# A change to a kernel

A Trainium2 kernel in raw Bass. Each change is traced through the code before it is run; then its result is given, and at the end why.

## The inputs

From the reference program:

~~~python
kernel_name = 'mk_rec_standalone_d1_rec_r8_6c65bb'
~~~

The reference program's inputs, by name, type and shape:

~~~text
r_dense_x: float32 [512, 13]
r_cat_idx: int32 [512, 26]
L0_rec_emb_table: float32 [26, 12500, 128]
L0_rec_Wd1: float32 [13, 512]
L0_rec_bd1: float32 [512]
L0_rec_Wd2: float32 [512, 256]
L0_rec_bd2: float32 [256]
L0_rec_Wdf: float32 [256, 128]
L0_rec_bdf: float32 [128]
L0_rec_Wt1: float32 [479, 1024]
L0_rec_bt1: float32 [1024]
L0_rec_Wt2: float32 [1024, 1024]
L0_rec_bt2: float32 [1024]
L0_rec_Wt3: float32 [1024, 512]
L0_rec_bt3: float32 [512]
L0_rec_Wt4: float32 [512, 256]
L0_rec_bt4: float32 [256]
L0_rec_Wo: float32 [256, 1]
L0_rec_bo: float32 [1]
~~~

## The kernel

This version passes the check below. Lines that stand in the diff are not repeated here, as marked.

~~~python
import concourse.bass as bass
from concourse import mybir
from contextlib import ExitStack
F32 = mybir.dt.float32
F32R = mybir.dt.float32r
I32 = mybir.dt.int32
U32 = mybir.dt.uint32
ALU = mybir.AluOpType
ACT = mybir.ActivationFunctionType
P = 128
N_CAT, N_CONT, E, VOCAB = 26, 13, 128, 12500
BATCH = 512
TILES = BATCH // P
BOT = [N_CONT, 512, 256, E]
NZ = N_CAT + 1
HALF = NZ // 2
PAIRS = NZ * HALF
PAIR_CHUNKS = 3
IC = NZ // PAIR_CHUNKS
PC = IC * HALF
TOP = [PAIRS + E, 1024, 1024, 512, 256]
M1, M2, M3 = (n // P for n in TOP[1:4])
# ... lines 23 to 31 stand in the diff
ACT_ZT, DVE_ZT = 5, 3
# ... lines 33 to 45 stand in the diff
for _name, _n in (("bd1", 4), ("bd2", 2), ("bdf", 1), ("bt1", M1), ("bo", 1)):
    COLS[_name] = _at
    _at += _n
N_SMALL = _at
ROW2, ROW3, ROW4, ROWO = 0, TOP[2], TOP[2] + TOP[3], TOP[2] + TOP[3] + TOP[4]
N_ROWS = ROWO + TOP[4]
def at_least(engine, sem, n):
    if n > 0:
        engine.wait_ge(sem, n)
def build(nc, x_t, cat_idx, emb, small, rows_in, wd1, wd2, wdf, wt1, wt2, wt3, wt4, out):
    ctx = ExitStack()
    with ctx:
        def sb(name, shape, dt=F32, where=ctx):
            return where.enter_context(nc.sbuf_tensor(name, shape, dt))
        def pb(name, shape, dt=F32):
            return ctx.enter_context(nc.psum_tensor(name, shape, dt))
        def sem(name):
            return ctx.enter_context(nc.semaphore(name))
        w1 = sb("w1", [P, PAIR_CHUNKS, TOP[1]])
        w2h = sb("w2h", [P, M1, TOP[2]], F32R)
        w3h = sb("w3h", [P, M2, TOP[3]], F32R)
        with ExitStack() as whole:
            w2 = sb("w2", [P, M1, TOP[2]], where=whole)
            w3 = sb("w3", [P, M2, TOP[3]], where=whole)
        w2l = sb("w2l", [P, M1, TOP[2]], F32R)
        w3l = sb("w3l", [P, M2, TOP[3]], F32R)
        w4 = sb("w4", [P, M3, TOP[4]])
        sm = sb("sm", [P, N_SMALL])
# ... lines 74 to 80 stand in the diff
        pre = sb("pre", [P, TILES, M1, P])
        ident = sb("ident", [P, P])
        row_of = sb("row_of", [P, TILES, N_CAT], I32)
# ... lines 84 to 104 stand in the diff
        a2l = sb("a2l", [P, M2, P], F32R)
        xc = act[:, 0, :][0:N_CONT, :]
        wd1_sb = a3[:].rearrange("p a b -> p (a b)")[0:N_CONT, :]
        flat_pre = pre[:].rearrange("p t m b -> p (t m b)")
        h1 = flat_pre[:, 0:4 * BATCH].rearrange("p (m b) -> p m b", m=4)
        h2 = flat_pre[:, 4 * BATCH:6 * BATCH].rearrange("p (m b) -> p m b", m=2)
        tp = pb("tp", [P, 2, 512])
        gp = pb("gp", [P, 4, 512])
        mp = pb("mp", [P, 2, 512])
        idx_in = sem("idx_in")
        bottom_in = sem("bottom_in")
        small_in = sem("small_in")
        wd2_in = sem("wd2_in")
        w1d_in = sem("w1d_in")
        w1_in = [sem(f"w1_in{c}") for c in range(PAIR_CHUNKS)]
        w4_in = sem("w4_in")
        rows_sem = sem("rows_sem")
        w_in = [sem(f"w_in{n}") for n in range(SPLIT_LOADS)]
        base_made = sem("base_made")
        ident_made = sem("ident_made")
        zeroed = sem("zeroed")
        idx_step = sem("idx_step")
        gathered = [[sem(f"gathered{p}_{g}") for g in range(NG)] for p in range(2)]
        bot_ready = sem("bot_ready")
        bot_out = sem("bot_out")
        pre_ready = sem("pre_ready")
        pre_out = sem("pre_out")
        w_hi = sem("w_hi")
        w_lo = sem("w_lo")
        ft_ready = sem("ft_ready")
# ... lines 135 to 142 stand in the diff
        pairs_ready = sem("pairs_ready")
        xt_ready = sem("xt_ready")
        l1_ready = sem("l1_ready")
        l1_out = sem("l1_out")
        a1_hi = sem("a1_hi")
        a1_lo = sem("a1_lo")
        l2_ready = sem("l2_ready")
        a2_hi = sem("a2_hi")
        a2_lo = sem("a2_lo")
        l3_ready = sem("l3_ready")
        raw_ready = sem("raw_ready")
        turned = sem("turned")
        a3_ready = sem("a3_ready")
# ... lines 156 to 176 stand in the diff
            return zt[:, :, :, f0:f0 + nf].rearrange(order)
# ... lines 178 to 186 stand in the diff
            k = 2 * (n - M1)
            return [w[:, k:k + 2, :].rearrange("p k n -> p (k n)") for w in (w3, w3h, w3l)]
        block = ctx.enter_context(nc.Block())
        @block.sync
        def _(sp):
            sp.dma_start(idx[:], cat_idx.rearrange("(t p) c -> p t c", p=P)).then_inc(idx_in, 16)
            sp.dma_start(wd1_sb[:], wd1).then_inc(bottom_in, 16)
            sp.dma_start(xc[:], x_t).then_inc(bottom_in, 16)
            sp.dma_start(sm[:], small).then_inc(small_in, 16)
            sp.dma_start(wd2_sb[:], wd2.rearrange("(k p) n -> p k n", p=P)).then_inc(wd2_in, 16)
            sp.wait_ge(idx_step, 4)
            sp.dma_start(wdf_sb[:], wdf.rearrange("(k p) n -> p k n", p=P)).then_inc(wd2_in, 16)
            def load_to_split(n):
                dst = split_weights(n)[0]
                if n < M1:
                    src = wt2[n * P:(n + 1) * P, :]
                else:
                    k = 2 * (n - M1)
                    src = wt3[k * P:(k + 2) * P, :].rearrange("(k p) n -> p k n", p=P)
                    dst = dst.rearrange("p (k n) -> p k n", k=2)
                sp.dma_start(dst, src).then_inc(w_in[n], 16)
            load_to_split(0)
            sp.dma_start(w1d[:], wt1[PAIRS:PAIRS + E, :]).then_inc(w1d_in, 16)
            for n in range(1, M1):
                if n >= 3:
                    sp.wait_ge(w_in[n - 2], 16)
                load_to_split(n)
            for c in range(PAIR_CHUNKS):
                if c < 2:
                    sp.wait_ge(w_in[M1 - 2 + c], 16)
                else:
                    sp.wait_ge(w1_in[0], 16)
                sp.dma_start(w1[0:PC, c, :], wt1[c * PC:(c + 1) * PC, :]).then_inc(w1_in[c], 16)
            for n in range(M1, SPLIT_LOADS):
                sp.wait_ge(w1_in[2] if n < M1 + 2 else w_in[n - 2], 16)
# ... lines 222 to 231 stand in the diff
            pool.memset(ident[:], 0.0).then_inc(ident_made, 1)
            pool.wait_ge(ident_made, 1)
            pool.affine_select(out=ident[:], in_=ident[:], compare_op=ALU.not_equal, fill=1.0, base=0,
                               pattern=[[-1, P]], channel_multiplier=1).then_inc(ident_made, 1)
            pool.wait_ge(idx_step, 4)
            for t in range(TILES):
                for f in range(N_CAT):
                    n = N_CAT * t + f
                    if n >= RING:
                        before, was = divmod(n - RING, N_CAT)
                        pool.wait_ge(ft_ready, NG * before + was // ZG + 1)
                    pool.indirect_dma_start(
                        out=rows[:, n % RING, :], out_offset=None, in_=emb.rearrange("c v e -> (c v) e"),
                        in_offset=bass.IndirectOffsetOnAxis(ap=row_of[:, t, f:f + 1].bitcast(U32), axis=0),
                    ).then_inc(gathered[t % 2][f // ZG], 16)
        @block.tensor
        def _(pe):
            def bottom():
                pe.wait_ge(bottom_in, 32)
                n = 0
                for m in range(4):
                    at_least(pe, bot_out, n - 1)
                    pe.matmul(mp[:, n % 2, :], wd1_sb[:, m * P:(m + 1) * P], xc[:], start=True, stop=True).then_inc(bot_ready, 1)
                    n += 1
                pe.wait_ge(wd2_in, 32)
                for m in range(2):
                    at_least(pe, bot_out, n - 1)
                    for k in range(4):
                        if m == 0:
                            pe.wait_ge(bot_out, k + 1)
                        last = pe.matmul(mp[:, n % 2, :], wd2_sb[:, k, m * P:(m + 1) * P], h1[:, k, :], start=(k == 0), stop=(k == 3))
                    last.then_inc(bot_ready, 1)
                    n += 1
                for k in range(2):
                    pe.wait_ge(bot_out, 4 + k + 1)
                    last = pe.matmul(mp[:, n % 2, :], wdf_sb[:, k, :], h2[:, k, :], start=(k == 0), stop=(k == 1))
                last.then_inc(bot_ready, 1)
            def dense_products(m):
                if m == 0:
                    pe.wait_ge(bot_out, 7)
                elif m >= 2:
                    pe.wait_ge(pre_out, m - 1)
                pe.matmul(mp[:, (m + 1) % 2, :], w1d[:, m * P:(m + 1) * P], dense_t[:], start=True, stop=True).then_inc(pre_ready, 1)
# ... lines 275 to 304 stand in the diff
                    if c == 0:
                        pe.wait_ge(xp_act, t + 1)
# ... lines 307 to 313 stand in the diff
                    for g in FEATURES_1[t].get(m, ()):
                        transpose_features(t + 1, g)
                    if m == 0:
                        pe.wait_ge(xt_ready, t + 1)
                    for k in range(PAIR_CHUNKS):
                        last = pe.matmul(tp[:, m // 4, (m % 4) * P:(m % 4 + 1) * P], w1[0:PC, k, m * P:(m + 1) * P], xt[0:PC, k, :],
# ... lines 320 to 329 stand in the diff
                    pe.wait_ge(w_lo, M1)
                at_least(pe, z4_ready, t)
                for n in range(PRODUCTS_2):
                    for g in FEATURES_2[t].get(n, ()):
                        transpose_features(t + 1, g)
                    if n == TURN_2:
                        turn(t, 0)
                    h, k, part = n // (3 * M1), n % (3 * M1) // 3, n % 3
                    cols = slice(h * HALF2, (h + 1) * HALF2)
                    if h == 0 and k % 4 == 0 and part == 0:
                        pe.wait_ge(a1_hi, 2 * t + k // 4 + 1)
                    if h == 0 and k % 4 == 0 and part == 2:
                        pe.wait_ge(a1_lo, 2 * t + k // 4 + 1)
                    a, w = ((a1h, w2h), (a1h, w2l), (a1l, w2h))[part]
                    last = pe.matmul(mp[:, h, :], a[:, k, :], w[:, k, cols], start=(k == 0 and part == 0), stop=(k == M1 - 1 and part == 2))
                    if k == M1 - 1 and part == 2:
                        last.then_inc(l2_ready, 1)
# ... lines 347 to 357 stand in the diff
                        pe.wait_ge(a2_hi, 2 * t + k // 4 + 1)
                    if k % 4 == 0 and part == 2:
# ... lines 360 to 370 stand in the diff
                for k in range(M3):
                    if t < TILES - 1 and k == 0:
                        pe.wait_ge(a3_ready, t + 1)
                    if t == TILES - 1 and k % 2 == 0:
                        pe.wait_ge(a3_ready, t + 1 + k // 2)
                    last = pe.matmul(mp[:, 1, 0:TOP[4]], a3[:, k, :], w4[:, k, :], start=(k == 0), stop=(k == M3 - 1))
                last.then_inc(l4_ready, 1)
            bottom()
            pe.wait_ge(ident_made, 2)
            for g in range(2):
                transpose_features(0, g)
            pe.wait_ge(w1d_in, 16)
            for m in range(4):
                dense_products(m)
            transpose_features(0, 2)
            for m in range(4, M1):
# ... lines 387 to 394 stand in the diff
            pe.wait_ge(pre_out, M1)
# ... lines 396 to 409 stand in the diff
            layer_3(t)
            for h in range(2):
                pe.wait_ge(raw_ready, 3 * t + 2 + h + 1)
                for c in range(2):
# ... lines 414 to 419 stand in the diff
                weights, high, _ = split_weights(n)
                sc.wait_ge(w_in[n], 16)
                sc.copy(high, weights).then_inc(w_hi, 1)
            def bottom_out(n):
                name, m, dst = (("bd1", n, h1[:, n, :]) if n < 4 else ("bd2", n - 4, h2[:, n - 4, :]) if n < 6 else ("bdf", 0, dense_t[:]))
                sc.wait_ge(bot_ready, n + 1)
                sc.activation(dst, mp[:, n % 2, :], ACT.Relu, bias=bias(name, m)).then_inc(bot_out, 1)
            def dense_products_out(m):
                sc.wait_ge(pre_ready, m + 1)
                sc.activation(pre[:, :, m, :], mp[:, (m + 1) % 2, :].rearrange("p (t b) -> p t b", t=TILES), ACT.Identity,
                              bias=bias("bt1", m)).then_inc(pre_out, 1)
            def features(t, g):
                sc.wait_ge(ft_ready, NG * t + g + 1)
                sc.copy(zt_features(g), transposed(g)).then_inc(zt_act, 1)
                if g == 0:
                    if t == 0:
# ... lines 436 to 453 stand in the diff
            def layer_2_hi(t, h):
                sc.wait_ge(turned, 3 * t + h + 1)
# ... lines 456 to 465 stand in the diff
            for n in range(4):
                bottom_out(n)
            split_hi(0)
            split_hi(1)
            bottom_out(4)
            split_hi(2)
            split_hi(3)
            bottom_out(5)
            split_hi(4)
            bottom_out(6)
            sc.wait_ge(zeroed, 2)
            features(0, 0)
            for m in range(4):
                dense_products_out(m)
            features(0, 2)
            for m in range(4, M1):
                dense_products_out(m)
                if m % 2:
# ... lines 484 to 494 stand in the diff
            for t in range(TILES - 1):
                for m in range(M1):
# ... lines 497 to 534 stand in the diff
            ve.tensor_scalar(idx_clip[:], idx[:], float(-VOCAB), float(VOCAB - 1), ALU.max, ALU.min).then_inc(idx_step, 1)
            ve.wait_ge(idx_step, 1)
            ve.tensor_scalar(idx_neg[:], idx_clip[:], 0.0, float(VOCAB), ALU.is_lt, ALU.mult).then_inc(idx_step, 1)
            ve.wait_ge(idx_step, 2)
            ve.tensor_tensor(idx[:], idx_clip[:], idx_neg[:], ALU.add).then_inc(idx_step, 1)
# ... lines 540 to 547 stand in the diff
                ve.tensor_tensor(low, weights, high.bitcast(F32), ALU.subtract).then_inc(w_lo, 1)
# ... lines 549 to 566 stand in the diff
                ve.wait_ge(l1_ready, 2 * t + h + 1)
                ve.tensor_tensor(act[:, h, :], tp[:, h, :], pre[:, t, 4 * h:4 * h + 4, :].rearrange("p m b -> p (m b)"), ALU.add).then_inc(l1_out, 1)
            def layer_1_lo(t, h):
                ve.wait_ge(a1_hi, 2 * t + h + 1)
                ve.scalar_tensor_tensor(out=a1l[:, 4 * h:4 * h + 4, :].rearrange("p m b -> p (m b)"), in0=act[:, h, :], scalar=0.0,
                                        in1=a1h[:, 4 * h:4 * h + 4, :].rearrange("p m b -> p (m b)").bitcast(F32),
                                        op0=ALU.max, op1=ALU.subtract).then_inc(a1_lo, 1)
            def layer_2_sum(t, h):
                ve.wait_ge(l2_ready, 2 * t + h + 1)
                ve.tensor_tensor(raw[:, h, :], mp[:, h, :], bc[:, ROW2 + h * HALF2:ROW2 + (h + 1) * HALF2], ALU.add).then_inc(raw_ready, 1)
            def layer_2_lo(t, h):
                ve.wait_ge(a2_hi, 2 * t + h + 1)
                ve.scalar_tensor_tensor(out=a2l[:, 4 * h:4 * h + 4, :].rearrange("p m b -> p (m b)"), in0=tp[:, h, :], scalar=0.0,
                                        in1=a2h[:, 4 * h:4 * h + 4, :].rearrange("p m b -> p (m b)").bitcast(F32),
                                        op0=ALU.max, op1=ALU.subtract).then_inc(a2_lo, 1)
            def layer_3_sum(t):
                ve.wait_ge(l3_ready, t + 1)
                ve.tensor_tensor(raw[:, 0, :], mp[:, 0, :], bc[:, ROW3:ROW3 + TOP[3]], ALU.add).then_inc(raw_ready, 1)
            def last_layers(t):
                ve.wait_ge(l4_ready, t + 1)
                ve.tensor_tensor(z4[:, 0, :], mp[:, 1, 0:TOP[4]], bc[:, ROW4:ROW4 + TOP[4]], ALU.add).then_inc(z4_ready, 1)
                ve.wait_ge(z4_ready, t + 1)
                ve.scalar_tensor_tensor(out=z4[:, 1, :], in0=z4[:, 0, :], scalar=0.0, in1=bc[:, ROWO:ROWO + TOP[4]], op0=ALU.max,
                                        op1=ALU.mult, accum_out=logits[:, t:t + 1]).then_inc(logits_ready, 1)
            for n in range(5):
                split_lo(n)
            features(0, 1)
            for n in range(5, 7):
# ... lines 595 to 605 stand in the diff
            ve.wait_ge(rows_sem, 16)
            for t in range(TILES - 1):
                for m in range(M1):
# ... lines 609 to 618 stand in the diff
                    if n == PRODUCTS_2 // 2:
                        layer_2_sum(t, 0)
                    for g in FEATURES_2[t].get(n, ()):
                        if g % 2:
                            features(t + 1, g)
                    if n == TURN_2:
                        layer_2_lo(t, 0)
                layer_2_sum(t, 1)
                for n in range(PRODUCTS_3):
# ... lines 628 to 645 stand in the diff
            ve.wait_ge(l3_ready, t + 1)
            for h in range(2):
                ve.tensor_tensor(raw[:, 0, 2 * h * P:2 * (h + 1) * P], mp[:, 0, 2 * h * P:2 * (h + 1) * P],
                                 bc[:, ROW3 + 2 * h * P:ROW3 + 2 * (h + 1) * P], ALU.add).then_inc(raw_ready, 1)
            last_layers(t)
def pair_rows():
    rows = []
    for i in range(NZ):
        for d in range(1, HALF + 1):
            lo, hi = sorted((i, (i + d) % NZ))
            rows.append(lo * (2 * NZ - lo - 1) // 2 + hi - lo - 1)
    return rows
def kernel(**inputs):
    import numpy as np
    import concourse.bacc as bacc
    from concourse.bass_utils import run_bass_kernel_spmd as run
    a = {k.replace("L0_rec_", ""): np.asarray(v) for k, v in inputs.items()}
    small = np.concatenate([np.broadcast_to(a[n], (P, 1)) if n == "bo" else a[n].reshape(-1, P).T for n in COLS], axis=1)
    order = pair_rows() + list(range(PAIRS, PAIRS + E))
    laid_out = {
        "x_t": a["r_dense_x"].T, "cat_idx": a["r_cat_idx"], "emb": a["emb_table"], "small": small,
# ... lines 667 to 673 stand in the diff
        arrays[f"in_{name}"] = x
        args.append(nc.dram_tensor(f"in_{name}", x.shape, mybir.dt.from_np(x.dtype), kind="ExternalInput").ap())
    args.append(nc.dram_tensor("out_0", (BATCH, 1), F32, kind="ExternalOutput").ap())
    build(nc, *args)
    r = run(nc, [arrays], core_ids=[0])
    return r.results[0]["out_0"]
~~~

## The check

Each version is built for the chip and then run in the instruction-level simulator with its race detector on. The run must end, and the outputs must be finite and agree with the reference within bounds. A version can fail by a data race, a semaphore race, a deadlock, NaN or inf, wrong values, a read of memory that it has not written, or a refusal by the build. The simulator fills memory that was never written with NaN and refuses most reads of bytes that still belong to an earlier tile.

## Change 1, to the kernel above

~~~diff
--- before.py
+++ after.py
@@ -23,9 +23,7 @@
 HALF2 = TOP[2] // 2
 Q = 4
 GROUPS = P // Q
-ROUNDS = 4
-ROUND = GROUPS // ROUNDS
-BANK = ROUND // 2
+SQ = 32
 ZG = 4
 Z_GROUPS = [(f, min(ZG, N_CAT - f)) for f in range(0, N_CAT, ZG)]
 NG = len(Z_GROUPS)
@@ -33,13 +31,14 @@
 RING = 38
 PRODUCTS_2, PRODUCTS_3 = 6 * M1, 3 * M2
 FEATURES_1 = [{1: [0], 3: [1], 6: [2]}, {0: [0], 1: [1], 4: [2]}, {0: [0], 1: [1], 3: [2], 7: [3]}, {}]
-FEATURES_2 = [{10: [3], 32: [4]}, {4: [3], 26: [4], 46: [5]}, {18: [4], 42: [5]}, {}]
-FEATURES_3 = [{4: [5], 16: [6]}, {10: [6]}, {2: [6]}, {}]
-GRAM_FROM = [PRODUCTS_3, 18, 9, PRODUCTS_3]
-TURN_AFTER = 6
-SUMS_3 = [0, 0, 1, 0]
-RELU_3 = [0, 0, 2, 0]
+FEATURES_2 = [{10: [3], 32: [4]}, {4: [3], 20: [4], 40: [5]}, {18: [4], 40: [5]}, {}]
+FEATURES_3 = [{2: [5], 16: [6]}, {2: [6]}, {0: [6]}, {}]
+GRAMS_AT = [PRODUCTS_3, 6, 6, PRODUCTS_3]
+PAIRS_AT = PRODUCTS_3 - 3
+GROUPS_BEFORE_TURN = 8
+TURN_3_AT, LAYER_4_AT = 1, 4
 TURN_2 = PRODUCTS_2 // 2 + 6
+TURN_2B = 6
 SPLIT_LOADS = M1 + M2 // 2
 COLS = {}
 _at = 0
@@ -74,7 +73,8 @@
         bc = sb("bc", [P, N_ROWS])
         rows = sb("rows", [P, RING, E])
         zt = sb("zt", [P, GROUPS, Q, 32])
-        s_ij = sb("s_ij", [P, NZ, GROUPS])
+        xb = sb("xb", [P, NZ + HALF, SQ])
+        xp = sb("xp", [P, NZ, HALF])
         raw = sb("raw", [P, 2, HALF2])
         xt = sb("xt", [P, PAIR_CHUNKS, P])
         dense_t = sb("dense_t", [P, BATCH])
@@ -84,21 +84,17 @@
         act = sb("act", [P, 2, HALF2])
         a3 = sb("a3", [P, M3, P])
         z4 = sb("z4", [P, 2, TOP[4]])
-        logits = sb("logits", [P, TILES])
-        probs = sb("probs", [P, TILES])
+        logits = sb("logits", [P, P])
+        probs = sb("probs", [TILES, P])
         table_warm = sb("table_warm", [P, 1])
         with ExitStack() as start:
-            xb = sb("xb", [P, NZ + HALF, 32], where=start)
-            with ExitStack() as first:
-                wdf_sb = sb("wdf_sb", [P, 2, BOT[3]], where=first)
-                idx = sb("idx", [P, TILES, N_CAT], I32, where=first)
-                idx_clip = sb("idx_clip", [P, TILES, N_CAT], I32, where=first)
-                idx_neg = sb("idx_neg", [P, TILES, N_CAT], I32, where=first)
-                base = sb("base", [P, TILES, N_CAT], I32, where=first)
-            xp = sb("xp", [P, NZ, HALF], where=start)
-            sb("gap", [P, 2 * M1 * P - 32 * (NZ + HALF) - PAIRS], where=start)
             w1d = sb("w1d", [P, TOP[1]], where=start)
             wd2_sb = sb("wd2_sb", [P, 4, BOT[2]], where=start)
+            wdf_sb = sb("wdf_sb", [P, 2, BOT[3]], where=start)
+            idx = sb("idx", [P, TILES, N_CAT], I32, where=start)
+            idx_clip = sb("idx_clip", [P, TILES, N_CAT], I32, where=start)
+            idx_neg = sb("idx_neg", [P, TILES, N_CAT], I32, where=start)
+            base = sb("base", [P, TILES, N_CAT], I32, where=start)
         a1h = sb("a1h", [P, M1, P], F32R)
         a1l = sb("a1l", [P, M1, P], F32R)
         a2h = sb("a2h", [P, M2, P], F32R)
@@ -135,8 +131,6 @@
         zt_act = sem("zt_act")
         zt_dve = sem("zt_dve")
         gram_ready = sem("gram_ready")
-        ex_act = sem("ex_act")
-        ex_dve = sem("ex_dve")
         xb_ready = sem("xb_ready")
         xp_act = sem("xp_act")
         xp_dve = sem("xp_dve")
@@ -156,21 +150,16 @@
         l4_ready = sem("l4_ready")
         z4_ready = sem("z4_ready")
         logits_ready = sem("logits_ready")
+        logits_turned = sem("logits_turned")
         probs_ready = sem("probs_ready")
         out_done = sem("out_done")
         def bias(name, m):
             return sm[:, COLS[name] + m:COLS[name] + m + 1]
-        def gram_banks(r):
-            return gp[:, 2 * (r % 2):2 * (r % 2) + 2, :]
-        def blocks(r, q):
-            n = BANK * Q * NZ
-            pairs = gram_banks(r)[32 * q:32 * q + NZ, :, 0:n].rearrange("p k (g c) -> p k g c", g=BANK)
-            return pairs[:, :, :, NZ * q:NZ * (q + 1)]
-        def sums(r, q):
-            return s_ij[32 * q:32 * q + NZ, :, ROUND * r:ROUND * (r + 1)].rearrange("p j (k g) -> p k g j", k=2)
+        def grams_by_column(n):
+            return gp[:, 0:2, :].rearrange("p k (g j) -> p j (k g)", j=SQ)[:, 0:n, :]
         def pairs_of(i0, n):
             flat = xb[:].rearrange("p a b -> p (a b)")
-            return bass.AP(tensor=flat.tensor, offset=flat.offset + 33 * i0 + 32, ap=[list(flat.ap[0]), [33, n], [32, HALF]])
+            return bass.AP(tensor=flat.tensor, offset=flat.offset + (SQ + 1) * i0 + SQ, ap=[list(flat.ap[0]), [SQ + 1, n], [SQ, HALF]])
         def zt_features(g):
             f0, nf = Z_GROUPS[g]
             order = "p g q f -> p q g f" if g % 2 == 0 else "p g q f -> p f q g"
@@ -178,9 +167,13 @@
         def transposed(g):
             nf = Z_GROUPS[g][1]
             order = "p (f q g) -> p q g f" if g % 2 == 0 else "p (f q g) -> p f q g"
-            return gp[:, g % 4, 0:nf * P].rearrange(order, f=nf, q=Q)
+            return gp[:, 2 + g % 2, 0:nf * P].rearrange(order, f=nf, q=Q)
         def turned_bank(t, h):
-            return gp[:, 0, :] if t == TILES - 1 and h == 3 else tp[:, h % 2, :]
+            if h < 2:
+                return tp[:, h, :]
+            if t == TILES - 1:
+                return tp[:, 0, :] if h == 2 else gp[:, 0, :]
+            return tp[:, 0, :] if t == 0 else gp[:, 0, :]
         def split_weights(n):
             if n < M1:
                 return [w[:, n, :] for w in (w2, w2h, w2l)]
@@ -222,10 +215,9 @@
                 load_to_split(n)
             sp.dma_start(w4[:], wt4.rearrange("(k p) n -> p k n", p=P)).then_inc(w4_in, 16)
             sp.dma_start(bc[:], bass.AP(tensor=rows_in.tensor, offset=rows_in.offset, ap=[[0, P], [1, N_ROWS]])).then_inc(rows_sem, 16)
-            for t in range(TILES):
-                sp.wait_ge(probs_ready, t + 1)
-                sp.dma_start(out[t * P:(t + 1) * P, :], probs[:, t:t + 1]).then_inc(out_done, 16)
-            sp.wait_ge(out_done, 16 * TILES)
+            sp.wait_ge(probs_ready, 1)
+            sp.dma_start(out.rearrange("(t p) c -> t (p c)", p=P), probs[:]).then_inc(out_done, 16)
+            sp.wait_ge(out_done, 16)
         @block.gpsimd
         def _(pool):
             pool.iota(base[:], pattern=[[0, TILES], [VOCAB, N_CAT]], base=0, channel_multiplier=0).then_inc(base_made, 1)
@@ -275,30 +267,28 @@
             def transpose_features(t, g):
                 f0, nf = Z_GROUPS[g]
                 pe.wait_ge(gathered[t % 2][g], 16 * nf * (t // 2 + 1))
-                if g == 0:
-                    at_least(pe, ex_act, ROUNDS * t)
-                    at_least(pe, ex_dve, ROUNDS * t)
+                if g == 2:
+                    pe.wait_ge(zt_act, ACT_ZT * t + 1)
+                elif g == 3:
+                    pe.wait_ge(zt_dve, DVE_ZT * t + 1)
                 elif g == 4:
-                    pe.wait_ge(zt_act, ACT_ZT * t + 1)
+                    pe.wait_ge(zt_act, ACT_ZT * t + 3)
                 elif g == 5:
-                    pe.wait_ge(zt_dve, DVE_ZT * t + 1)
+                    pe.wait_ge(zt_dve, DVE_ZT * t + 2)
                 elif g == 6:
-                    pe.wait_ge(zt_act, ACT_ZT * t + 3)
+                    pe.wait_ge(zt_act, ACT_ZT * t + 4)
                 for n in range(nf):
-                    last = pe.transpose(gp[:, g % 4, n * P:(n + 1) * P], rows[:, (N_CAT * t + f0 + n) % RING, :], ident[:])
+                    last = pe.transpose(gp[:, 2 + g % 2, n * P:(n + 1) * P], rows[:, (N_CAT * t + f0 + n) % RING, :], ident[:])
                 last.then_inc(ft_ready, 1)
-            def gram(t, g):
-                r, k = divmod(g, ROUND)
-                if g == 0:
+            def grams(t, g0, g1):
+                if g0 == 0:
                     pe.wait_ge(zt_act, ACT_ZT * (t + 1))
                     pe.wait_ge(zt_dve, DVE_ZT * (t + 1))
-                if k == 0 and r >= 2:
-                    pe.wait_ge(ex_act, ROUNDS * t + r - 1)
-                    pe.wait_ge(ex_dve, ROUNDS * t + r - 1)
-                n = Q * NZ
-                last = pe.matmul(gram_banks(r)[:, k // BANK, n * (k % BANK):n * (k % BANK + 1)],
-                                 zt[:, g, :, :].rearrange("p q f -> p (q f)"), zt[:, g, :, 0:NZ], start=True, stop=True)
-                if k == ROUND - 1:
+                for g in range(g0, g1):
+                    for q in range(Q):
+                        c = SQ * (g % 16)
+                        last = pe.matmul(gp[SQ * q:SQ * (q + 1), g // 16, c:c + NZ], zt[:, g, q, :], zt[:, g, q, 0:NZ], start=True, stop=True)
+                if g1 == GROUPS:
                     last.then_inc(gram_ready, 1)
             def transpose_pairs(t):
                 for c in range(PAIR_CHUNKS):
@@ -307,7 +297,7 @@
                     if c == 1:
                         pe.wait_ge(xp_dve, t + 1)
                     src = xp[:, IC * c:IC * (c + 1), :].rearrange("p i d -> p (i d)")
-                    last = pe.transpose(tp[0:PC, 1, c * P:(c + 1) * P], src, ident[:])
+                    last = pe.transpose(gp[0:PC, 1, c * P:(c + 1) * P], src, ident[:])
                 last.then_inc(pairs_ready, 1)
             def layer_1(t):
                 for m in range(M1):
@@ -320,10 +310,14 @@
                                          start=(k == 0), stop=(k == PAIR_CHUNKS - 1))
                     if m % 4 == 3:
                         last.then_inc(l1_ready, 1)
+                    if t >= 2 and m == TURN_3_AT:
+                        turn(t - 1, 2)
+                    if t >= 2 and m == LAYER_4_AT:
+                        layer_4(t - 1)
             def turn(t, h):
                 pe.wait_ge(raw_ready, 3 * t + h + 1)
                 for c in range(4):
-                    last = pe.transpose(tp[:, h % 2, c * P:(c + 1) * P], raw[:, h % 2, c * P:(c + 1) * P], ident[:])
+                    last = pe.transpose(turned_bank(t, h)[:, c * P:(c + 1) * P], raw[:, h % 2, c * P:(c + 1) * P], ident[:])
                 last.then_inc(turned, 1)
             def layer_2(t):
                 if t == 0:
@@ -347,11 +341,14 @@
             def layer_3(t):
                 if t == 0:
                     pe.wait_ge(w_lo, SPLIT_LOADS)
-                done = 0
                 for n in range(PRODUCTS_3):
                     for g in FEATURES_3[t].get(n, ()):
                         transpose_features(t + 1, g)
-                    if n == PRODUCTS_3 // 2:
+                    if n == GRAMS_AT[t]:
+                        grams(t + 1, 0, GROUPS)
+                    if n == PAIRS_AT and GRAMS_AT[t] < PRODUCTS_3:
+                        transpose_pairs(t + 1)
+                    if n == TURN_2B:
                         turn(t, 1)
                     k, part = n // 3, n % 3
                     if k % 4 == 0 and part == 0:
@@ -360,11 +357,7 @@
                         pe.wait_ge(a2_lo, 2 * t + k // 4 + 1)
                     a, w = ((a2h, w3h), (a2h, w3l), (a2l, w3h))[part]
                     last = pe.matmul(mp[:, 0, :], a[:, k, :], w[:, k, :], start=(n == 0), stop=(n == PRODUCTS_3 - 1))
-                    if n >= GRAM_FROM[t]:
-                        gram(t + 1, done)
-                        done += 1
                 last.then_inc(l3_ready, 1)
-                return done
             def layer_4(t):
                 if t == 0:
                     pe.wait_ge(w4_in, 16)
@@ -387,8 +380,7 @@
                 dense_products(m)
             for g in range(3, NG):
                 transpose_features(0, g)
-            for g in range(GROUPS):
-                gram(0, g)
+            grams(0, 0, GROUPS)
             transpose_pairs(0)
             for c in range(PAIR_CHUNKS):
                 pe.wait_ge(w1_in[c], 16)
@@ -396,14 +388,13 @@
             for t in range(TILES - 1):
                 layer_1(t)
                 layer_2(t)
-                done = layer_3(t)
-                for g in range(done, done + TURN_AFTER):
-                    gram(t + 1, g)
-                turn(t, 2)
-                for g in range(done + TURN_AFTER, GROUPS):
-                    gram(t + 1, g)
-                layer_4(t)
-                transpose_pairs(t + 1)
+                layer_3(t)
+                if t == 0:
+                    grams(1, 0, GROUPS_BEFORE_TURN)
+                    turn(0, 2)
+                    grams(1, GROUPS_BEFORE_TURN, GROUPS)
+                    layer_4(0)
+                    transpose_pairs(1)
             t = TILES - 1
             layer_1(t)
             layer_2(t)
@@ -414,6 +405,8 @@
                     last = pe.transpose(turned_bank(t, 2 + h)[:, c * P:(c + 1) * P], raw[:, 0, (2 * h + c) * P:(2 * h + c + 1) * P], ident[:])
                 last.then_inc(turned, 1)
             layer_4(t)
+            pe.wait_ge(logits_ready, TILES)
+            pe.transpose(mp[:, 0, 0:P], logits[:], ident[:]).then_inc(logits_turned, 1)
         @block.scalar
         def _(sc):
             def split_hi(n):
@@ -436,18 +429,11 @@
                         sc.wait_ge(bot_out, 7)
                     sc.copy(zt[:, :, :, N_CAT].rearrange("p g q -> p q g"),
                             dense_t[:, t * P:(t + 1) * P].rearrange("p (q g) -> p q g", q=Q)).then_inc(zt_act, 1)
-            def extract(t, r):
-                if r == 0:
-                    at_least(sc, xb_ready, 2 * t)
-                sc.wait_ge(gram_ready, ROUNDS * t + r + 1)
-                for q in range(2):
-                    last = sc.copy(sums(r, q), blocks(r, q))
-                last.then_inc(ex_act, 1)
             def pairs_out(t):
                 sc.wait_ge(xb_ready, 2 * t + 1)
                 sc.copy(xp[:, 0:NZ - HALF, :], pairs_of(0, NZ - HALF)).then_inc(xp_act, 1)
                 sc.wait_ge(pairs_ready, t + 1)
-                sc.copy(xt[0:PC, :, :].rearrange("p c b -> p (c b)"), tp[0:PC, 1, 0:PAIR_CHUNKS * P]).then_inc(xt_ready, 1)
+                sc.copy(xt[0:PC, :, :].rearrange("p c b -> p (c b)"), gp[0:PC, 1, 0:PAIR_CHUNKS * P]).then_inc(xt_ready, 1)
             def layer_1_hi(t, h):
                 sc.wait_ge(l1_out, 2 * t + h + 1)
                 sc.activation(a1h[:, 4 * h:4 * h + 4, :].rearrange("p m b -> p (m b)"), act[:, h, :], ACT.Relu).then_inc(a1_hi, 1)
@@ -456,10 +442,10 @@
                 sc.activation(a2h[:, 4 * h:4 * h + 4, :].rearrange("p m b -> p (m b)"), tp[:, h, :], ACT.Relu).then_inc(a2_hi, 1)
             def relu_3(t):
                 sc.wait_ge(turned, 3 * t + 3)
-                sc.activation(a3[:].rearrange("p m b -> p (m b)"), tp[:, 0, :], ACT.Relu).then_inc(a3_ready, 1)
-            def sigmoid(t):
-                sc.wait_ge(logits_ready, t + 1)
-                sc.activation(probs[:, t:t + 1], logits[:, t:t + 1], ACT.Sigmoid, bias=bias("bo", 0)).then_inc(probs_ready, 1)
+                sc.activation(a3[:].rearrange("p m b -> p (m b)"), turned_bank(t, 2), ACT.Relu).then_inc(a3_ready, 1)
+            def sigmoid():
+                sc.wait_ge(logits_turned, 1)
+                sc.activation(probs[:], mp[0:TILES, 0, 0:P], ACT.Sigmoid, bias=sm[0:TILES, COLS["bo"]:COLS["bo"] + 1]).then_inc(probs_ready, 1)
             sc.wait_ge(ident_made, 2)
             sc.activation(table_warm[:], ident[:, 0:1], ACT.Sigmoid)
             sc.wait_ge(small_in, 16)
@@ -484,11 +470,9 @@
                     split_hi(5 + m // 2 - 2)
             split_hi(7)
             features(0, 4)
+            features(0, 6)
             split_hi(M1)
             split_hi(M1 + 1)
-            features(0, 6)
-            for r in range(ROUNDS):
-                extract(0, r)
             pairs_out(0)
             split_hi(M1 + 2)
             split_hi(M1 + 3)
@@ -497,38 +481,36 @@
                     for g in FEATURES_1[t].get(m, ()):
                         if g % 2 == 0:
                             features(t + 1, g)
-                    if m == M1 - 2:
+                    if t >= 2 and m == TURN_3_AT + 1:
+                        relu_3(t - 1)
+                    if m == M1 - 3:
                         layer_1_hi(t, 0)
                 layer_1_hi(t, 1)
                 for n in range(PRODUCTS_2):
                     for g in FEATURES_2[t].get(n, ()):
                         if g % 2 == 0:
                             features(t + 1, g)
-                    if t >= 1 and n == 1:
-                        sigmoid(t - 1)
                     if n == TURN_2:
                         layer_2_hi(t, 0)
                 for n in range(PRODUCTS_3):
                     for g in FEATURES_3[t].get(n, ()):
                         if g % 2 == 0:
                             features(t + 1, g)
-                    if n == PRODUCTS_3 // 2:
+                    if n == TURN_2B:
                         layer_2_hi(t, 1)
-                for r in range(ROUNDS):
-                    if r == RELU_3[t]:
-                        relu_3(t)
-                    extract(t + 1, r)
+                if t == 0:
+                    relu_3(0)
                 pairs_out(t + 1)
             t = TILES - 1
+            relu_3(t - 1)
             layer_1_hi(t, 0)
             layer_1_hi(t, 1)
-            sigmoid(t - 1)
             layer_2_hi(t, 0)
             layer_2_hi(t, 1)
             for h in range(2):
                 sc.wait_ge(turned, 3 * t + 2 + h + 1)
                 sc.activation(a3[:, 2 * h:2 * h + 2, :].rearrange("p m b -> p (m b)"), turned_bank(t, 2 + h)[:, 0:2 * P], ACT.Relu).then_inc(a3_ready, 1)
-            sigmoid(t)
+            sigmoid()
         @block.vector
         def _(ve):
             ve.wait_ge(idx_in, 16)
@@ -540,8 +522,8 @@
             ve.wait_ge(idx_step, 3)
             ve.wait_ge(base_made, 1)
             ve.tensor_tensor(row_of[:], idx[:], base[:], ALU.add).then_inc(idx_step, 1)
-            ve.memset(s_ij[:], 0.0).then_inc(zeroed, 1)
-            ve.memset(zt[:, :, :, NZ:32], 0.0).then_inc(zeroed, 1)
+            ve.memset(zt[:, :, :, NZ:SQ], 0.0).then_inc(zeroed, 1)
+            ve.memset(logits[:], 0.0).then_inc(zeroed, 1)
             def split_lo(n):
                 weights, high, low = split_weights(n)
                 ve.wait_ge(w_hi, n + 1)
@@ -549,18 +531,10 @@
             def features(t, g):
                 ve.wait_ge(ft_ready, NG * t + g + 1)
                 ve.tensor_copy(zt_features(g), transposed(g)).then_inc(zt_dve, 1)
-            def extract(t, r):
-                if r == 0:
-                    at_least(ve, xb_ready, 2 * t)
-                ve.wait_ge(gram_ready, ROUNDS * t + r + 1)
-                for q in range(2, Q):
-                    last = ve.tensor_copy(sums(r, q), blocks(r, q))
-                last.then_inc(ex_dve, 1)
             def turn_sums(t):
-                ve.wait_ge(ex_act, ROUNDS * (t + 1))
-                ve.wait_ge(ex_dve, ROUNDS * (t + 1))
+                ve.wait_ge(gram_ready, t + 1)
                 for x, n in ((xb[:, 0:NZ, :], NZ), (xb[:, NZ:NZ + HALF, :], HALF)):
-                    ve.transpose(x.rearrange("p j i -> p (j i)"), s_ij[:, 0:n, :].rearrange("p j g -> p (j g)")).then_inc(xb_ready, 1)
+                    ve.transpose(x, grams_by_column(n)).then_inc(xb_ready, 1)
                 ve.wait_ge(xb_ready, 2 * (t + 1))
                 ve.tensor_copy(xp[:, NZ - HALF:NZ, :], pairs_of(NZ - HALF, HALF)).then_inc(xp_dve, 1)
             def layer_1_sum(t, h):
@@ -595,11 +569,9 @@
                 split_lo(n)
             features(0, 3)
             split_lo(7)
+            features(0, 5)
             split_lo(M1)
             split_lo(M1 + 1)
-            features(0, 5)
-            for r in range(ROUNDS):
-                extract(0, r)
             turn_sums(0)
             split_lo(M1 + 2)
             split_lo(M1 + 3)
@@ -609,10 +581,12 @@
                     for g in FEATURES_1[t].get(m, ()):
                         if g % 2:
                             features(t + 1, g)
-                    if m == M1 // 2 - 1:
+                    if m == M1 // 2:
                         layer_1_sum(t, 0)
                     if m == M1 - 2:
                         layer_1_lo(t, 0)
+                    if t >= 2 and m == M1 - 1:
+                        last_layers(t - 1)
                 layer_1_sum(t, 1)
                 layer_1_lo(t, 1)
                 for n in range(PRODUCTS_2):
@@ -628,18 +602,21 @@
                     for g in FEATURES_3[t].get(n, ()):
                         if g % 2:
                             features(t + 1, g)
-                    if n == PRODUCTS_3 // 2:
+                    if n == TURN_2B:
                         layer_2_lo(t, 1)
-                for r in range(ROUNDS):
-                    if r == SUMS_3[t]:
-                        layer_3_sum(t)
-                    extract(t + 1, r)
-                turn_sums(t + 1)
-                last_layers(t)
+                if t == 0:
+                    layer_3_sum(0)
+                    turn_sums(1)
+                    last_layers(0)
+                else:
+                    turn_sums(t + 1)
+                    layer_3_sum(t)
             t = TILES - 1
-            for h in range(2):
-                layer_1_sum(t, h)
-                layer_1_lo(t, h)
+            layer_1_sum(t, 0)
+            layer_1_lo(t, 0)
+            last_layers(t - 1)
+            layer_1_sum(t, 1)
+            layer_1_lo(t, 1)
             for h in range(2):
                 layer_2_sum(t, h)
                 layer_2_lo(t, h)
@@ -667,7 +644,7 @@
         "rows": np.concatenate([a[n].reshape(1, -1) for n in ("bt2", "bt3", "bt4", "Wo")], axis=1), "wd1": a["Wd1"], "wd2": a["Wd2"], "wdf": a["Wdf"],
         "wt1": a["Wt1"][order], "wt2": a["Wt2"], "wt3": a["Wt3"], "wt4": a["Wt4"],
     }
-    nc = bacc.Bacc("TRN2", target_bir_lowering=False, num_devices=1)
+    nc = bacc.Bacc("TRN2", target_bir_lowering=False, num_devices=1, dynamic_dma_scratch_size=8192)
     arrays, args = {}, []
     for name, x in laid_out.items():
         x = np.ascontiguousarray(x)
~~~

### Trace

1. Hunks in the diff's order.
- Constants: `ROUNDS`, `ROUND`, `BANK` go and `SQ = 32` comes. The `FEATURES_*` tables move, and `GRAMS_AT`, `PAIRS_AT`, `TURN_2B`, `TURN_3_AT`, `LAYER_4_AT` are added.
- SBUF: `s_ij` is dropped, and `xb` and `xp` leave the `start` overlay. `logits` becomes [128,128] and `probs` [4,128]. `wdf_sb`, `idx*` and `base` now lie behind `w1d` and `wd2_sb`.
- Semaphores: `ex_act` and `ex_dve` go, `logits_turned` comes.
- Views: `grams_by_column` reads `gp` banks 0-1. `transposed` uses banks 2-3. `turned_bank` uses `tp` or `gp` bank 0.
- sync: one output DMA.
- PE: new `transpose_features` waits; `grams` makes 128 column-tile matmuls; `transpose_pairs` writes `gp` bank 1 instead of `tp` bank 1; `turn(t-1, 2)` and `layer_4(t-1)` move into `layer_1`; a last transpose of `logits`.
- ACT: `extract` is gone, the pairs copy reads `gp` bank 1, one `sigmoid`.
- DVE: `extract` is gone, `turn_sums` transposes straight from PSUM, and sums are reordered.
- Builder: DMA scratch of 8192.

2. Space, in fp32 words per partition. w1 3072, w2h 8192, w3h 4096, w2l/w3l 12288 (over w2/w3), w4 1024, sm 16, bc 2048, rows 4864, zt 4096, xb 1280, xp 351, raw 1024, xt 384, dense_t 512, pre 4096, ident 128, row_of 104, act 1024, a3 512, z4 512, logits 128, probs 128, table_warm 1, a1h to a2l 4096. That is 53976 words, 215904 bytes. The Trainium skill gives 224 KiB (229376 bytes) per partition; less 8192 that is 221184. The sum fits, and it explains the smaller scratch.

3. Does the new overlay clobber anything? `a1h` (1024 words) lies on `w1d`, `a1l` on `wd2_sb` (4*256 words), and `a2h` on `wdf_sb`, `idx*`, `base`. The first `a1h` write waits `l1_out`, which follows `l1_ready` from PE, after `dense_products` and `bottom` on the same queue. `a2h` waits `turned`, still later. Closed.

4. Feature banks are `2 + g % 2`. ACT counts per tile: g0 1, dense 2, g2 3, g4 4, g6 5. DVE counts: g1 1, g3 2, g5 3. Group 2 waits `ACT_ZT * t + 1` (g0 read), g3 waits DVE 1, g4 waits ACT 3 (g2 read), g5 waits DVE 2, g6 waits ACT 4 (g4 read). Group 0 of tile t+1 follows `grams(t)`, which waited for all 5 and 3. Each wait names the right reader.

5. Gram operands. The output is `gp[SQ * q:SQ * (q + 1), g // 16, c:c + NZ]`: starts 0/32/64/96, 32 partitions, K=128, M=32, N=27. The Trainium skill allows column tiles at those starts and access by different column tiles to one bank. `start=True` clears bits only, and no group accumulates over two matmuls. Columns 27..31 of each block stay unwritten; `grams_by_column(n)` takes j below 27, so nothing unwritten is read. `(k g)` merges because 16*32 = 512. The zero pad of `zt` comes before `zeroed` reaches 2, which ACT waits for before it feeds `zt_act`.

6. `ve.transpose(x, grams_by_column(n))` gives xb[32q+g, j, i] for 27 and then 13 values of j, as the old flattened form did. Whether the builder takes this 3-D PSUM view is not settled by the printed code.

7. Who still reads `gp` banks 0-1 when PE next writes them? Readers on DVE: `for x, n in ((xb[:, 0:NZ, :], NZ), (xb[:, NZ:NZ + HALF, :], HALF))`, each with `.then_inc(xb_ready, 1)`. The first brings `xb_ready` to 2t+1 and the second to 2t+2. ACT's `pairs_out` has `sc.wait_ge(xb_ready, 2 * t + 1)`, so it starts after the first transpose only. Its own data is safe: `pairs_of(0, 14)` reaches j = 13+13 = 26. It then increments `xp_act`.

8. PE, tile 0: after `grams(0, 0, GROUPS)` comes `transpose_pairs(0)`. For c=0 the only wait is `pe.wait_ge(xp_act, t + 1)`, that is 1; the `xp_dve` wait stands at c=1. It then writes `gp[0:PC, 1, c * P:(c + 1) * P]`: partitions 0..116, bank 1, columns 0..127. The second DVE transpose reads both banks, j 0..12; for bank 1 that is columns 0..12, 32..44 and so on, on all partitions. The bytes overlap, as do bank and quadrants.

9. Is there another order? The chain into c=0 is first transpose, `xb_ready` 1, ACT copy, `xp_act` 1, PE. The second transpose's completion is known through `xb_ready` 2, which DVE alone waits for, or through `xp_dve`, which PE waits for only at c=1. PE order gives nothing, since its earlier instructions are the grams. `gram_ready` runs the other way. So the write for c=0 and the second read are unordered. The old target `tp[0:PC, 1, ...]` had no DVE reader there, and the old transposes read `s_ij`.

10. Timing for tile 0: the second transpose reads 13*32 = 416 elements from PSUM, about (120+416)/0.96 ≈ 560 ns by the skill's cycle formula. ACT's copy is 14*13 = 182 elements, about (224+182)/1.2 ≈ 340 ns, started when the first transpose ends. PE can therefore write while DVE is reading, and the Trainium skill says a TensorE write and a VectorE read in one bank and quadrant collide. The same holds at `PAIRS_AT` in tiles 1 and 2: the last DVE wait there is `a2_lo`, from before `turn_sums`.

11. Remaining places. `xb` rewrite: grams(t+1) waits `zt_act` from ACT instructions after `pairs_out(t)`, so ordered. `xp` rewrite: `gram_ready` follows the old pair transposes on PE. `turn(t-1, 2)` into `gp` bank 0 waits `raw_ready`, and DVE runs `layer_3_sum` after `turn_sums`; closed. `grams(3)` rewrites bank 0 after `layer_4(1)`, which waited `a3_ready`. `mp` bank 1: `at_least(pe, z4_ready, t)` holds layer 2 behind `last_layers(t-1)`.

12. Deadlock: at t=2, PE issues g0, `turn(1, 2)` at m=1, g2 at m=3, `layer_4(1)` at m=4. ACT runs features 0, `relu_3(1)` at m=2, features 2: the same order. `grams` at n=6 needs g6, issued at n=2 or n=0. No cycle appears. The last transpose waits `logits_ready` 4, and all of `logits` was zeroed first.

13. Forecast: the first fault is met in tile 0, where PE's c=0 pair transpose writes `gp` bank 1 while the second `xb` transpose on DVE may still be reading it, with no wait between them. It exists on every schedule as a missing order. The less certain risk is a refusal of the tiled matmul or the 3-D transpose by the build. A data race is expected.

Verdict before the run: it fails with a data race (chance of passing: 10 in 100).

### Result

The version failed with a data race.

~~~text
PsumBankConflict: PSUM bank conflict (core 0): PE WRITE(gp) and the earlier DVE READ(gp) both use PSUM bank 3, partitions 0-31, and nothing orders them: the earlier instruction is DVE instruction #21 and engine PE is only synchronized with DVE instructions through #20.
Prior Instruction I-1928 : DVE StreamTranspose out=[dt.float32@xb_set+864:[[1280, 128], [1, 416]]] in=[dt.float32@gp_set:[[2048, 128], [1, 13], [32, 32]]]  update:S[xb_ready]++1
Current Instruction I-693 :  PE Matmult wait:S[xp_act]>=1 out=[dt.float32@gp_set+512:[[2048, 117], [1, 128]]] in=[dt.float32@ident_set:[[128, 128], [1, 128]], dt.float32@xp_set:[[351, 128], [1, 117]]] start_tensor_calc=True stop_tensor_calc=True is_transpose=True tile_size=(128, 128) tile_position=(0, 0) 
~~~

## Trying a fix

Steps 7 to 9 found this fault. PE I-693 is the c=0 pair transpose at gp_set+512, waiting only xp_act>=1; DVE I-1928, writing xb_set+864 (27*32), is the second transpose, instruction #21, while PE knows DVE through #20. PE lacks the wait xb_ready>=2(t+1) before its first write.

~~~diff
--- before.py
+++ after.py
@@ -294,4 +294,5 @@
                 for c in range(PAIR_CHUNKS):
                     if c == 0:
+                        pe.wait_ge(xb_ready, 2 * (t + 1))
                         pe.wait_ge(xp_act, t + 1)
                     if c == 1:
~~~

The count 2(t+1) is reached only when both DVE reads of the gram banks are complete, so every pair transpose follows them, in all tiles. The reads need gram_ready, which PE raises earlier, so no cycle arises; the next tile's increments need grams issued after this wait. No space is added. The remaining risk is a later fault hidden by this one, in the moved turn, layer 4 or the final logits transpose, whose printed waits appear complete. Chance of passing: 86 in 100.

The patched version passed the check.

The run confirms that the added wait removes the reported conflict and that no other fault was hidden behind it in the simulator; the patched version was not run on a chip. The patch cures the fault and keeps the whole change. It gives up only the overlap of the c == 0 transpose with the second DVE read, which was unsafe. Raising ACT's `sc.wait_ge(xb_ready, 2 * t + 1)` to both transposes would also do, but would hold back its copy.

## Why change 1 failed

The deciding rule is on the Trainium skill's PSUM page: a TensorE write and a VectorE read in one bank and quadrant must be ordered. Before the change the pair transposes wrote `tp` while DVE's transposes read `s_ij` in SBUF, so they shared no bank. The page says an overlap in time raises `PSUM_COLLISION` and spoils the read; here c == 0 also overwrites gram columns still to be read. A chip would be harmed whenever the two overlap.

The trace in hindsight. Steps 7 to 9 decided it, and the result confirms the pair and the tile.

The build refusals that steps 6 and 13 left open, the three-dimensional PSUM view and the column-tile matmuls, did not occur: the failing version reached the race detector, and the patched version passed with the same operands. Step 10's durations are estimates; no run shows them. Step 1 is wrong in one small point that does not bear on the fault: of the `FEATURES_*` tables only `FEATURES_2` and `FEATURES_3` change, and `FEATURES_1` stays as it was.

To carry over. When a change moves a PE write into a PSUM bank and quadrant that another engine reads with several instructions, check that the wait before the first write covers the last read, not merely the read that feeds the data.
